# A change to a kernel

A Trainium2 kernel in Tile for eight cores. Each change is traced through the code before it is run; then its result is given, and at the end why.

## The inputs

From the reference program:

~~~python
kernel_name = 'mk_adj_preln_d2_adj_r2_c37f3e'
~~~

The reference program's inputs, by name, type and shape, before any split over the cores:

~~~text
x: bfloat16 [64, 128, 128]
adj: bfloat16 [128, 128]
L0_gnn_Wg0: bfloat16 [128, 128]
L0_gnn_bg0: bfloat16 [128]
L0_gnn_Wg1: bfloat16 [128, 128]
L0_gnn_bg1: bfloat16 [128]
L0_gnn_Wih: bfloat16 [4, 512, 128]
L0_gnn_Whh: bfloat16 [4, 512, 128]
L0_gnn_bih: bfloat16 [4, 512]
L0_gnn_bhh: bfloat16 [4, 512]
L1_gnn_W1: bfloat16 [256, 128]
L1_gnn_b1: bfloat16 [256]
L1_gnn_g1: bfloat16 [256]
L1_gnn_be1: bfloat16 [256]
L1_gnn_W2: bfloat16 [128, 256]
L1_gnn_b2: bfloat16 [128]
L1_gnn_g2: bfloat16 [128]
L1_gnn_be2: bfloat16 [128]
~~~

## The kernel

This version passes the check below. Parts that the changes do not touch are left out, as marked.

~~~python
from contextlib import ExitStack
from concourse import mybir, bass
from concourse.libnrt import (
    PhysicalAddress,
    get_dma_mask_from_physical,
    logical_to_physical_core_id,
)
BF = mybir.dt.bfloat16
F16 = mybir.dt.float16
F32 = mybir.dt.float32
I32 = mybir.dt.int32
AF = mybir.ActivationFunctionType
OP = mybir.AluOpType
ET = mybir.EngineType
NODE = 128
GROUPS = [list(range(8))]
EPS = 1e-5
RS_SEED, RS_A, RS_B = 1594953875.3161333, -2.25330519, 2.28251879
SLOT_GATE = (1, 0, 2, 3)
F_, I_, G_, O_ = range(4)
AHEAD = ("p", "q")
BON = (1500, 1200, 300, 0)
MIDB = 0
FXE = ("ACT",) * 4
XC_ENG = ("DVE", "POOL", "POOL", "POOL")
LN_SETS = ((0,), (1,), (2,), (3,))
WIN = 0
HOLD = 0.3
GAP = 0
def input_shard_spec():
    return {"x": (("core_a", "core_b", "hbm"), None, None)}
def _phys(node_id):
    return [logical_to_physical_core_id(k, node_id, trn_type="TRN2") for k in range(NODE)]
class Bank:
    def __init__(self, shy):
        self.shy, self.keep, self.slot, self.left, self.end = shy, False, None, 0, 0.0
    def __call__(self):
        return self.ap
class Op:
    pass
class Sched:
    LAT = {
# ... lines 43 to 45 left out
    def __init__(self):
        self.ops, self.writers, self.avail, self.banks = [], {}, {}, []
    def bank(self, shy=False):
        b = Bank(shy)
        self.banks.append(b)
        return b
    def op(self, eng, cost, fn, r=(), w=(), ps=(), bonus=0):
        o = Op()
        o.eng = eng if isinstance(eng, dict) else {eng: cost}
        o.fn, o.r, o.w, o.ps, o.bonus = fn, tuple(r), tuple(w), tuple(ps), bonus
        o.deps, o.users, o.ext = set(), [], 0.0
        for k in o.r:
            o.ext = max(o.ext, self.avail.get(k, 0.0))
            for d in self.writers.get(k, ()):
                o.deps.add(d)
        for b in o.ps:
            b.left += 1
        for d in o.deps:
            d.users.append(o)
        for k in o.w:
            self.writers.setdefault(k, []).append(o)
        o.idx = len(self.ops)
        self.ops.append(o)
        return o
    def lat(self, a, b):
        return self.LAT.get((a, b), 200 if a == "PE" else 160)
    def run(self, psum, t0=0.0):
        for o in reversed(self.ops):
            c = min(o.eng.values())
# ... lines 75 to 83 left out
        def place(b):
            opts = [i for i in range(8) if slots[i] is None]
            if b.shy and len(opts) < 3:
                return None
            return min(((freed[i], i) for i in opts), default=None)
# ... lines 89 to 135 left out
        for o in sorted(order, key=lambda o: (o.start, o.idx)):
            o.fn(o.on)
        self.makespan = max(free.values())
def kernel(tc, ins, outs):
    nc = tc.nc
    P = 128
    ins = {k: (v if isinstance(v, bass.AP) else v[tuple(slice(None) for _ in v.shape)]) for k, v in ins.items()}
    NG = 2
    GB = 4
    R = GB * P
    NS = 4
    SB = 2
    H = SB * P
    ENG = {"PE": nc.tensor, "ACT": nc.scalar, "DVE": nc.vector, "POOL": nc.gpsimd}
    with ExitStack() as es:
        const = es.enter_context(tc.tile_pool(name="const", bufs=1))
        psp = es.enter_context(tc.tile_pool(name="psp", bufs=1, space=bass.MemoryType.PSUM))
        psum = [psp.tile([P, 512], F32, name=f"ps{i}") for i in range(8)]
        count = [0]
        def T(shape, dt, name):
            count[0] += 1
            return const.tile(shape, dt, name=f"{name}_{count[0]}")
        xs = [T([P, GB, P], BF, "xs") for g in range(NG)]
        xsrc = ins["x"].rearrange("(g b) t d -> g t b d", g=NG)
        adj = T([P, P], BF, "adj")
        wg = [T([P, P], BF, "wg") for k in range(2)]
# ... lines 162 to 168 left out
        w2 = T([P, 2, P], BF, "w2")
        xp = [T([P, 4, P], BF, "xp") for g in range(NG)]
        wih_src = ins["L0_gnn_Wih"].rearrange("p (g m) h -> m p g h", g=4)
        whh_src = ins["L0_gnn_Whh"].rearrange("p (g m) h -> m p g h", g=4)
        for t in bg:
            nc.vector.memset(t[:], 0.0)
        nc.sync.dma_start(out=xs[0][:, 0:2], in_=xsrc[0][:, 0:2])
        nc.sync.dma_start(out=adj[:], in_=ins["adj"])
        nc.sync.dma_start(out=xs[0][:, 2:4], in_=xsrc[0][:, 2:4])
        nc.sync.dma_start(out=wg[0][:], in_=ins["L0_gnn_Wg0"])
        nc.sync.dma_start(out=bg[0][0:1, :], in_=ins["L0_gnn_bg0"].unsqueeze(0))
        nc.sync.dma_start(out=xs[1][:], in_=xsrc[1])
        nc.sync.dma_start(out=wg[1][:], in_=ins["L0_gnn_Wg1"])
        nc.sync.dma_start(out=bg[1][0:1, :], in_=ins["L0_gnn_bg1"].unsqueeze(0))
        nc.sync.dma_start(out=wih[:, 0], in_=wih_src[:, 0])
        nc.sync.dma_start(out=bihr[:], in_=ins["L0_gnn_bih"].rearrange("p (g m) -> (p g) m", g=4))
        nc.sync.dma_start(out=bhhr[:], in_=ins["L0_gnn_bhh"].rearrange("p (g m) -> (p g) m", g=4))
        for p in range(1, 4):
            nc.sync.dma_start(out=wih[:, p], in_=wih_src[:, p])
            nc.sync.dma_start(out=whh[:, p], in_=whh_src[:, p])
        nc.sync.dma_start(out=w1[:], in_=ins["L1_gnn_W1"].rearrange("(k c) d -> c k d", k=2))
        nc.sync.dma_start(out=w2[:], in_=ins["L1_gnn_W2"].rearrange("o (k c) -> o k c", k=2))
        nc.sync.dma_start(out=gbr[0:2], in_=ins["L1_gnn_g1"].rearrange("(k c) -> k c", k=2))
        nc.sync.dma_start(out=gbr[2:4], in_=ins["L1_gnn_be1"].rearrange("(k c) -> k c", k=2))
        nc.sync.dma_start(out=gbr[4:5], in_=ins["L1_gnn_g2"].unsqueeze(0))
        nc.sync.dma_start(out=gbr[5:6], in_=ins["L1_gnn_be2"].unsqueeze(0))
        for g in range(NG):
            nc.sync.dma_start(
                out=xp[g][:],
                in_=ins["x"].flatten().rearrange("(g p j d) -> g p j d", g=NG, p=P, j=4)[g],
            )
        S = Sched()
        S.avail = {
            "xs0": 2500, "adj": 2800, "xs1": 3100, "wg0": 3500, "bg0": 3800, "xs2": 4500, "xs3": 4500, "wg1": 4600, "bg1": 4900,
            "wih0": 5400, "bih": 5900, "wih1": 7000, "whh1": 7800, "wih2": 8600, "whh2": 9400,
            "wih3": 10200, "whh3": 11000, "w1": 11400, "w2": 11600, "gbr": 13000, "xp": 14500,
        }
        def mm(out, lhsT, rhs, start, stop):
            nc.tensor.matmul(out, lhsT=lhsT, rhs=rhs, start=start, stop=stop)
        def evac(e, out, in_, relu=False):
            if e == "ACT":
                nc.scalar.activation(out, in_, AF.Relu if relu else AF.Copy)
            elif relu:
                nc.vector.tensor_scalar(out, in_, 0.0, None, OP.max)
            else:
                nc.vector.tensor_copy(out, in_)
        def ev(n):
            return {"ACT": 51 + 0.833 * n, "DVE": 68 + 1.04 * n}
        def pe(n):
            return 0.5 * n + 5
        def dve(n, mode):
            return 64 + n * {1: 1.04, 2: 0.52, 4: 0.26}[mode]
        def rsqrt(S, key, out, v, n, bonus=0):
            y = T([P, n], F32, "rs_y")[:]
            t = T([P, n], F32, "rs_t")[:]
            u = T([P, n], F32, "rs_u")[:]
            q = T([P, n], F32, "rs_q")[:]
            V = nc.vector
            S.op("DVE", 71, lambda e: V.tensor_scalar(y.bitcast(I32), v.bitcast(I32), -0.5, RS_SEED, OP.mult, OP.add),
                 [key + "v"], [key + "y"], bonus=bonus)
            if n == 1:
                S.op("DVE", 73, lambda e: V.scalar_tensor_tensor(u, y, v, y, OP.mult, OP.mult),
                     [key + "y"], [key + "u"], bonus=bonus)
            else:
                S.op("DVE", 73, lambda e: V.tensor_tensor(t, y, y, OP.mult), [key + "y"], [key + "t"], bonus=bonus)
                S.op("DVE", 73, lambda e: V.tensor_tensor(u, t, v, OP.mult), [key + "t"], [key + "u"], bonus=bonus)
            S.op("DVE", 73, lambda e: V.scalar_tensor_tensor(q, u, RS_A, u, OP.add, OP.mult),
                 [key + "u"], [key + "q"], bonus=bonus)
            S.op("DVE", 73, lambda e: V.scalar_tensor_tensor(out, q, RS_B, y, OP.add, OP.mult),
                 [key + "q", key + "y"], [key + "o"], bonus=bonus)
        dummy = T([P, 1], F32, "dummy")
        warm = T([P, 512], BF, "warm")
        idf = T([P, P], F32, "idf")
        idb = T([P, P], BF, "idb")
        idb2 = T([P, P], BF, "idb2")
        idc = T([P, P], BF, "idc")
        ones = T([P, 1], BF, "ones")
        id4 = T([P, 4, P], BF, "id4")
        zg = T([P, 4, 8, 256], BF, "zg")
        msg1 = T([P, 2, 3], F32, "msg1")
        msg2 = T([P, 3], F32, "msg2")
        BIG = 1e6
        S.op("DVE", 60, lambda e: nc.vector.memset(dummy[:], 0.0), (), ["dummy"], bonus=BIG)
        S.op("ACT", 1400, lambda e: nc.scalar.activation(dummy[:], dummy[:], AF.Sigmoid), ["dummy"], (), bonus=BIG)
        S.op("DVE", 274, lambda e: nc.vector.memset(warm[:], 0.0), (), ["warm"], bonus=BIG)
        S.op("DVE", 10, lambda e: nc.vector.memset(ones[:], 1.0), (), ["ones"], bonus=BIG)
        S.op("POOL", 1100, lambda e: nc.gpsimd.memset(idf[:], 0.0), (), ["idf0"], bonus=BIG)
        S.op("POOL", 350, lambda e: nc.gpsimd.affine_select(
            out=idf[:], in_=idf[:], compare_op=OP.not_equal, fill=1.0, base=0,
            pattern=[[-1, P]], channel_multiplier=1), ["idf0"], ["idf"], bonus=BIG)
        S.op("DVE", 135, lambda e: nc.vector.tensor_copy(idb[:], idf[:]), ["idf"], ["idb"], bonus=BIG)
        S.op("DVE", 135, lambda e: nc.vector.tensor_scalar(idb2[:], idf[:], 2.0, None, OP.mult), ["idf"], ["idb2"])
        S.op("DVE", 135, lambda e: nc.vector.tensor_scalar(idc[:], idf[:], -1.0 / P, None, OP.add), ["idf"], ["idc"])
        wb = S.bank()
        wb2 = S.bank()
        def idle_mm(b, at):
            S.avail[f"t{at}"] = at
            S.op("PE", 132, lambda e: mm(b()[:, 0:256], warm[:, 0:P], warm[:, 0:256], True, True),
                 ["warm", f"t{at}"], (), [b], bonus=-1e6)
        for i in range(21):
            idle_mm(wb, 300 + 220 * i)
        for i in range(12):
            idle_mm(wb, 5000 + 330 * i)
        adjT = T([P, P], BF, "adjT")
        rs2 = T([P, 2, P], BF, "rs2")
        b1 = S.bank()
        S.op("PE", 107, lambda e: mm(b1()[:, 0:P], adj[:], idb[:], True, True), ["adj", "idb"], ["adjTp"], [b1], bonus=5000)
        S.op(ev(P), 0, lambda e: evac(e, adjT[:], b1()[:, 0:P]), ["adjTp"], ["adjT"], [b1], bonus=5000)
        S.op("DVE", 70, lambda e: nc.vector.memset(rs2[:], 0.0), (), ["rs2z"], bonus=BIG)
        b2 = S.bank()
        S.op("PE", 107, lambda e: mm(b2()[0:1, 0:P], ones[:], adjT[:], True, True), ["adjT", "ones"], ["rsp"], [b2])
        S.op("ACT", 270, lambda e: evac(e, rs2[0:1], b2()[0:1, 0:P].unsqueeze(1).to_broadcast([1, 2, P])),
             ["rsp", "rs2z"], ["rs2"], [b2])
        wT = {}
        def weights(p, src, w, early=False):
            t = T([P, 4, P], BF, f"wT{p}{src}")
            wT[p, src] = t
            b = S.bank()
            first = 1 if p == 0 else 0
            def tr(e):
                for s in range(first, 4):
                    mm(b()[:, s * P : (s + 1) * P], w[:, p, SLOT_GATE[s], :], (idb2 if s == G_ else idb)[:],
                       s == first, s == 3)
            def cp(e):
                evac(e, t[:, first:4, :].rearrange("p s m -> p (s m)"), b()[:, first * P :])
            n = (4 - first) * P
            S.op("PE", pe(n), tr, [f"w{src}h{p}" if src == "i" else f"whh{p}", "idb", "idb2"], [f"wTp{p}{src}"], [b])
            S.op(ev(n), 0, cp, [f"wTp{p}{src}"], [f"wT{p}{src}"], [b])
        biasT = T([P, 4, 4], F16, "biasT")
        gbT = T([P, 6], F32, "gbT")
        bb_ = S.bank()
        def bias_mm(e):
            mm(bb_()[:, 0:16], bihr[:], idb[0:16, 0:16], True, False)
            mm(bb_()[:, 0:16], bhhr[:], idb[0:16, 0:16], False, True)
        def bias_cp(e):
            v = bb_()[:, 0:16].rearrange("p (l g) -> p l g", g=4)
            nc.vector.tensor_copy(biasT[:, :, 1:4:2], v[:, :, 0:4:3])
            nc.vector.tensor_copy(biasT[:, :, 0], v[:, :, 1])
            nc.vector.tensor_scalar(biasT[:, :, 2], v[:, :, 2], 2.0, None, OP.mult)
        S.op("PE", 30, bias_mm, ["bih", "idb"], ["biasp"], [bb_])
        S.op("DVE", 215, bias_cp, ["biasp"], ["bias"], [bb_])
        gbb = S.bank()
        S.op("PE", 10, lambda e: mm(gbb()[:, 0:6], gbr[:], idb[0:6, 0:6], True, True), ["gbr", "idb"], ["gbp"], [gbb], bonus=-1e5)
        S.op("DVE", 71, lambda e: nc.vector.tensor_copy(gbT[:], gbb()[:, 0:6]), ["gbp"], ["gbT"], [gbb])
        xc = [T([P, GB, P], F16, "xc") for g in range(NG)]
        hT = [T([P, R], F16, "hT") for g in range(NG)]
        zT = [T([P, R], BF, "zT") for g in range(NG)]
        def bonus(s):
            return BON[s]
        def head_ln(ss):
            n = SB * len(ss)
            B = bonus(ss[0])
# ... lines 321 to 325 left out
            for i in range(n):
                s = ss[i // SB]
                x = xs[s // 2][:, 2 * (s % 2) + i % SB, :]
                S.op("DVE", 202, lambda e, i=i, x=x: nc.vector.bn_stats(st[:, i, :], x), [f"xs{s}"], [k + f"st{i}"], bonus=B)
                S.op("DVE", 75, lambda e, i=i: nc.vector.bn_aggr(mv[:, i, :], st[:, i, :]),
                     [k + f"st{i}"], [k + f"mv{i}"], bonus=B)
            S.op("DVE", 71, lambda e: nc.vector.tensor_scalar(ve[:], mv[:, :, 1], EPS, None, OP.add),
                 [k + f"mv{i}" for i in range(n)], [k + "v"], bonus=B)
            rsqrt(S, k, rstd[:], ve[:], n, bonus=B)
            for i in range(n):
# ... lines 336 to 338 left out
                c = xc[s // 2][:, 2 * (s % 2) + b, :]
                S.op(XC_ENG[s], {"DVE": 163, "POOL": 574}[XC_ENG[s]], lambda e, i=i, x=x, c=c: ENG[e].tensor_scalar(
                    c, x, mv[:, i, 0:1], None, OP.subtract), [k + f"mv{i}"], [f"xc{s}", f"xc{s}{b}"], bonus=B)
                def apply(e, i=i, s=s, b=b, c=c):
                    if e == "ACT":
                        nc.scalar.activation(h0[s][:, b, :], c, AF.Relu, scale=rstd[:, i : i + 1])
                    else:
                        nc.vector.tensor_scalar(h0[s][:, b, :], c, 0.0, rstd[:, i : i + 1], OP.max, OP.mult)
                S.op(H0_ENG[s], 0, apply, [f"xc{s}{b}", k + "o"], [f"h{s}_h0{b}"], bonus=B)
        h0 = [T([P, SB, P], BF, "h0") for s in range(NS)]
        H0_ENG = [{"DVE": 163, "ACT": 300}] * NS
        def head(s):
            B = bonus(s)
# ... lines 352 to 354 left out
            q = [S.bank() for i in range(4)]
            a1 = T([P, H], BF, "a1")
            z1 = T([P, SB, P], BF, "z1")
            u2 = T([P, SB, P], BF, "u2")
            for i in range(SB):
                S.op("PE", pe(P), lambda e, i=i: mm(q[0]()[:, blk[i]], h0[s][:, i, :], adjT[:], True, True),
                     [k + f"h0{i}", "adjT"], [k + "a"], [q[0]], bonus=B)
            S.op(ev(H), 0, lambda e: evac(e, a1[:], q[0]()[:, 0:H]), [k + "a"], [k + "b"], [q[0]], bonus=B)
# ... lines 363 to 368 left out
            def s3(e):
                for i in range(SB):
                    mm(q[2]()[:, blk[i]], z1[:, i, :], wg[1][:], i == 0, i == SB - 1)
# ... lines 372 to 376 left out
            def s4(e):
                for i in range(SB):
                    mm(q[3]()[:, blk[i]], u2[:, i, :], adjT[:], False, i == SB - 1)
# ... lines 380 to 383 left out
        def lstm_step(s, p, t, xin, n, hout, key, rk, wk):
            B = bonus(s)
# ... lines 386 to 390 left out
            def ps():
                return b().rearrange("p (s n) -> p s n", s=4)
            def pre0(e):
                mm(ps()[:, s0:4, 0:n], idb[:], biasT[:, pi, s0:4].unsqueeze(2).to_broadcast([P, m, n]), True, False)
            def pre1(e, j):
                mm(ps()[:, j, 0:n], wT[pi, "i"][:, j, :], xin, False, t == 0 and j == 3)
            def rec(e):
                for j in range(4):
                    mm(ps()[:, j, 0:n], wT[pi, "h"][:, j, :], hst[key, t - 1][:, 0:n], False, j == 3)
# ... lines 400 to 412 left out
            G = T([P, 4, n], F16, "G")
# ... lines 414 to 417 left out
            S.op("DVE", dve(n, 1), lambda e: nc.vector.scalar_tensor_tensor(
                ig[:], G[:, G_, :], -0.5, G[:, I_, :], OP.add, OP.mult), [k + "G"], [k + "ig"], bonus=B)
# ... lines 420 to 426 left out
                S.op("DVE", dve(n, 2), lambda e: nc.vector.tensor_tensor(c[:], fc[:], ig[:], OP.add),
                     [k + "fc", k + "ig"], [k + "c"], bonus=B)
# ... lines 429 to 437 left out
                S.op("DVE", dve(n, 2), lambda e: nc.vector.tensor_tensor(h[:], G[:, O_, :], th[:], OP.mult),
                     [k + "G", k + "th"], [k + "h"], bonus=B)
            else:
                def fin(e):
                    o, tt = G[:, O_, :], th[:]
                    if len(hout.shape) == 3:
                        o = o.rearrange("p (b w) -> p b w", b=hout.shape[1])
                        tt = tt.rearrange("p (b w) -> p b w", b=hout.shape[1])
                    nc.vector.tensor_tensor(hout, o, tt, OP.mult)
                S.op("DVE", dve(n, 2 if p == 1 else 1), fin, [k + "G", k + "th"], [wk], bonus=B)
        def lstm(s):
            g, b0 = s // 2, 2 * (s % 2)
            for i in range(SB):
                sl = slice((b0 + i) * P, (b0 + i + 1) * P)
                lstm_step(s, 1, 0, zT[g][:, sl], P, hT[g][:, sl], (s, 1, i), [f"zT{s}"], f"hT{s}_1")
            for p in range(2, 5):
                nw = P // p
                v = hT[g].rearrange("p (b t) -> p b t", b=GB)[:, b0 : b0 + SB, 0 : nw * p]
                v = v.rearrange("p b (w q) -> p b w q", q=p)
                for t in range(p):
                    lstm_step(s, p, t, v[:, :, :, t], SB * nw, v[:, :, :, p - 1] if t == p - 1 else None,
                              (s, p), [f"hT{s}_{p-1}"], f"hT{s}_{p}")
        AhT = T([P, P], BF, "AhT")
        w1T = T([P, 2, P], BF, "w1T")
        w2T = T([P, 2, P], BF, "w2T")
        def prep_layer1():
            V = nc.vector
            L = -1e5
            dg = T([P, P], BF, "dg")
            an = T([P, P], F32, "an")
            As = T([P, P], BF, "As")
            deg = T([P, 1], F32, "deg")
            dinv = T([P, 1], F32, "dinv")
            mones = T([P, 1], BF, "mones")
            b = S.bank()
            S.op("POOL", 40, lambda e: nc.gpsimd.memset(mones[:], -1.0), (), ["mones"], bonus=L)
            S.op("POOL", 400, lambda e: nc.gpsimd.tensor_tensor(dg[:], adj[:], idb[:], OP.mult), ["adj", "idb"], ["dg"], bonus=L)
            S.op("POOL", 400, lambda e: nc.gpsimd.tensor_tensor(an[:], adj[:], idf[:], OP.add), ["adj", "idf"], ["an"], bonus=L)
            def degree(e):
                mm(b()[:, 0:1], adj[:], ones[:], True, False)
                mm(b()[:, 0:1], adjT[:], ones[:], False, False)
                mm(b()[:, 0:1], dg[:], mones[:], False, True)
            S.op("PE", 30, degree, ["adj", "adjT", "ones", "dg", "mones"], ["csum"], [b], bonus=L)
            S.op("DVE", 70, lambda e: V.tensor_scalar(deg[:], b()[:, 0:1], 1.0, None, OP.add), ["csum"], ["degv"], [b], bonus=L)
            rsqrt(S, "deg", dinv[:], deg[:], 1, bonus=L)
            S.op("POOL", 400, lambda e: nc.gpsimd.tensor_scalar(As[:], an[:], dinv[:], float(P) ** 0.5, OP.mult, OP.mult),
                 ["an", "dego"], ["As"], bonus=L)
            b2 = S.bank()
            S.op("PE", 70, lambda e: mm(b2()[:, 0:P], As[:], idb[:], True, True), ["As", "idb"], ["AsT"], [b2], bonus=L)
            def scaled(e):
                if e == "ACT":
                    nc.scalar.activation(AhT[:], b2()[:, 0:P], AF.Copy, scale=dinv[:])
                else:
                    V.tensor_scalar(AhT[:], b2()[:, 0:P], dinv[:], None, OP.mult)
            S.op({"ACT": 251, "DVE": 258}, 0, scaled, ["AsT", "dego"], ["AhT"], [b2], bonus=L)
            for w, wt, nm in ((w1, w1T, "w1"), (w2, w2T, "w2")):
                b3 = S.bank()
                def tr(e, w=w, b3=b3):
                    for k in range(2):
                        mm(b3()[:, k * P : (k + 1) * P], w[:, k, :], idb[:], k == 0, k == 1)
                S.op("PE", 140, tr, [nm, "idb"], [nm + "p"], [b3], bonus=L)
                S.op(ev(H), 0, lambda e, wt=wt, b3=b3: evac(e, wt[:].rearrange("p k m -> p (k m)"), b3()[:, 0 : 2 * P]),
                     [nm + "p"], [nm + "T"], [b3], bonus=L)
        st1 = T([P, 2, NS, 6], F32, "st1")
        u1 = {(g, kk): S.bank() for g in range(NG) for kk in range(2)}
        us = [T([P, 2, R], F16, "us") for g in range(NG)]
        def mid(s):
            B = bonus(s) + MIDB
            g, b0 = s // 2, 2 * (s % 2)
            k = f"m{s}"
            V = nc.vector
            ss = T([P, SB], F32, "lc_ss")
            ve = T([P, SB], F32, "lc_ve")
            rstd = T([P, SB], F32, "lc_rstd")
            junk = T([P, SB, P], BF, "lc_junk")
            fx = T([P, SB, P], BF, "fx")
            ag = T([P, H], BF, "ag")
            q, q2 = S.bank(), S.bank()
            blk = [slice(i * P, (i + 1) * P) for i in range(SB)]
            S.op("PE", pe(H), lambda e: mm(q()[:, 0:H], idb[:], xc[g][:, b0 : b0 + SB, :], True, False),
                 [f"xc{s}", "idb", f"L{(s, 4)}3q"], [k + "x"], [q], bonus=B)
            def x2(e):
                for i in range(SB):
                    mm(q()[:, blk[i]], hT[g][:, (b0 + i) * P : (b0 + i + 1) * P], idc[:], False, i == SB - 1)
            S.op("PE", pe(H), x2, [f"hT{s}_4", "idc", k + "x"], [k + "y"], [q], bonus=B)
            for i in range(SB):
                S.op("ACT", 251, lambda e, i=i: nc.scalar.activation(
                    junk[:, i, :], q()[:, blk[i]], AF.Square, accum_out=ss[:, i : i + 1]), [k + "y"], [k + "ss"], [q], bonus=B)
            S.op("DVE", 73, lambda e: V.tensor_scalar(ve[:], ss[:], P * EPS, None, OP.add), [k + "ss"], [k + "v"], bonus=B)
            rsqrt(S, k, rstd[:], ve[:], SB, bonus=B)
            def apply(e):
                if e == "ACT":
                    for i in range(SB):
                        nc.scalar.activation(fx[:, i, :], q()[:, blk[i]], AF.Relu, scale=rstd[:, i : i + 1])
                else:
                    V.scalar_tensor_tensor(
                        fx[:], q()[:, 0:H].rearrange("p (b d) -> p b d", b=SB), 0.0,
                        rstd[:].unsqueeze(2).to_broadcast([P, SB, P]), OP.max, OP.mult)
            S.op({FXE[s]: {"ACT": 502, "DVE": 390}[FXE[s]]}, 0, apply, [k + "o", k + "y"], [k + "fx"], [q], bonus=B)
            def agg(e):
                for i in range(SB):
                    mm(q2()[:, blk[i]], fx[:, i, :], AhT[:], i == 0, i == SB - 1)
            S.op("PE", pe(H), agg, [k + "fx", "AhT"], [k + "g"], [q2], bonus=B)
            S.op(ev(H), 0, lambda e: evac(e, ag[:], q2()[:, 0:H]), [k + "g"], [k + "ag"], [q2], bonus=B)
            hs = slice(b0 * P, b0 * P + H)
            for kk in range(2):
                u = u1[g, kk]
                S.op("PE", pe(H), lambda e, kk=kk, u=u: mm(u()[:, hs], w1T[:, kk, :], ag[:], True, True),
                     [k + "ag", "w1T"] + ([f"m{s-1}u{kk}"] if s % 2 else []), [k + f"u{kk}"], [u], bonus=B)
            for kk in range(2):
                u = u1[g, kk]
                S.op("DVE", 332, lambda e, kk=kk, u=u: V.bn_stats(st1[:, kk, s, :], u()[:, hs]),
                     [k + f"u{kk}"], [f"st1_{s}" if s == 0 else "st1", k + f"st{kk}"], [u], bonus=B)
                S.op(ev(H), 0, lambda e, kk=kk, u=u: evac(e, us[g][:, kk, hs], u()[:, hs]),
                     [k + f"st{kk}"], (), [u], bonus=-3e5)
        def eps1():
            S.op("DVE", 70, lambda e: nc.vector.tensor_scalar(
                st1[:, :, 0, 2], st1[:, :, 0, 2], NG * R * EPS, None, OP.add), ["st1_0"], ["st1"], bonus=-1e5)
        weights(0, "i", wih, early=True)
        for ss in LN_SETS:
            head_ln(ss)
        for s in range(NS):
            head(s)
        for p in range(1, 4):
            weights(p, "i", wih)
            weights(p, "h", whh)
        for s in range(NS):
            lstm(s)
        prep_layer1()
        for s in range(NS):
            mid(s)
        for i in range(4):
            for r in range(0, 8, 2):
                S.op("POOL", 400, lambda e, i=i, r=r: nc.gpsimd.memset(zg[:, i, r : r + 2, :].bitcast(F32), 0.0), (), (), bonus=-2e5)
        S.op("POOL", 550, lambda e: nc.gpsimd.tensor_copy(id4[:], idb[:].unsqueeze(1).to_broadcast([P, 4, P])),
             ["idb"], ["id4"], bonus=-2e5)
        S.op("POOL", 40, lambda e: nc.gpsimd.memset(msg1[:], 1.0), (), ["msg1i"])
        S.op("POOL", 40, lambda e: nc.gpsimd.memset(msg2[:], 1.0), (), ["msg2i"])
        eps1()
        for i in range(24):
            idle_mm(wb2, 38000 + 300 * i)
        for kk in range(2):
            S.op("DVE", 75, lambda e, kk=kk: nc.vector.bn_aggr(msg1[:, kk, 1:3], st1[:, kk].rearrange("p g s -> p (g s)")),
                 ["st1", "msg1i"], ["msg1"])
        with tc.manual_schedule(engines={ET.PE, ET.Activation, ET.DVE, ET.Pool}):
            S.run(psum)
        print("phase 1 estimate", S.makespan)
        yps, zps = psum[0:2], psum[2:6]
        def idle(n, out):
            for i in range(n):
                mm(out[:, 0:256], warm[:, 0:P], warm[:, 0:256], True, True)
        gat1 = T([P, 8, 2, 3], F32, "gat1")
        with tc.collective(replica_groups=GROUPS, shared_outs=[gat1[:]], sems=2) as cc:
            inc = cc.remote_dma_broadcast_einops(
                gat1[:], msg1[:], remote_sem=cc.sems[0], local_sem=cc.sems[1], repeat="R p h f -> S p R h f"
            )
            cc.wait_inc(cc.sems[0], inc, acquire=[gat1[:]])
            cc.wait_inc(cc.sems[1], nc.gpsimd.remote_dma_broadcast_local_sem_inc, acquire_for_writing=[msg1[:]],
                        block_collective=True)
        def rsqrt_times(out, v, y, g, n):
            u, q, yg = T([P, n], F32, "ru"), T([P, n], F32, "rq"), T([P, n], F32, "ryg")
            V = nc.vector
            V.tensor_scalar(y.bitcast(I32), v.bitcast(I32), -0.5, RS_SEED, OP.mult, OP.add)
            for k in range(n):
                V.scalar_tensor_tensor(u[:, k : k + 1], y[:, k : k + 1], v[:, k : k + 1], y[:, k : k + 1], OP.mult, OP.mult)
            V.tensor_tensor(yg[:], y, g, OP.mult)
            V.scalar_tensor_tensor(q[:], u[:], RS_A, u[:], OP.add, OP.mult)
            V.scalar_tensor_tensor(out, q[:], RS_B, yg[:], OP.add, OP.mult)
        mv1 = T([P, 2, 2], F32, "mv1")
        a1 = T([P, 2], F32, "a1c")
        pb1 = T([P, 2], F32, "pb1")
        y1 = T([P, 2], F32, "y1")
        h1 = [T([P, 2, R], BF, "h1") for g in range(NG)]
        y16 = [T([P, R], F16, "y16") for g in range(NG)]
        st2 = T([P, NG, 6], F32, "st2")
        beB = T([P, P], F32, "beB")
        ORDER = {ET.PE, ET.Activation, ET.DVE}
        with tc.manual_schedule(engines=ORDER):
            V = nc.vector
            idle(16, yps[0])
            V.tensor_copy(beB[:], gbT[:, 5:6].to_broadcast([P, P]))
            for k in range(2):
                V.bn_aggr(mv1[:, k, :], gat1[:, :, k, :])
            rsqrt_times(a1[:], mv1[:, :, 1], y1[:], gbT[:, 0:2], 2)
            for k in range(2):
                V.scalar_tensor_tensor(
                    pb1[:, k : k + 1], a1[:, k : k + 1], mv1[:, k, 0:1], gbT[:, 2 + k : 3 + k], OP.mult, OP.subtract)
            for g in range(NG):
                for k in range(2):
                    V.tensor_scalar(h1[g][:, k, :], us[g][:, k, :], a1[:, k : k + 1], pb1[:, k : k + 1], OP.mult, OP.max)
            for g in range(NG):
                for k in range(2):
                    mm(yps[g][:], w2T[:, k, :], h1[g][:, k, :], k == 0, k == 1)
            for g in range(NG):
                V.bn_stats(st2[:, g, :], yps[g][:])
                if g == 0:
                    V.tensor_scalar(st2[:, 0, 2:3], st2[:, 0, 2:3], NG * R * EPS, None, OP.add)
                nc.scalar.activation(y16[g][:], yps[g][:], AF.Copy)
            V.bn_aggr(msg2[:, 1:3], st2[:].rearrange("p g s -> p (g s)"))
        gat2 = T([P, 8, 3], F32, "gat2")
        with tc.collective(replica_groups=GROUPS, shared_outs=[gat2[:]], sems=2) as cc:
            inc = cc.remote_dma_broadcast_einops(
                gat2[:], msg2[:], remote_sem=cc.sems[0], local_sem=cc.sems[1], repeat="R p f -> S p R f"
            )
            cc.wait_inc(cc.sems[0], inc, acquire=[gat2[:]])
            cc.wait_inc(cc.sems[1], nc.gpsimd.remote_dma_broadcast_local_sem_inc, acquire_for_writing=[msg2[:]],
                        block_collective=True)
        mv2 = T([P, 2], F32, "mv2")
        a2 = T([P, 1], F32, "a2")
        y2 = T([P, 1], F32, "y2")
        mB = T([P, P], F32, "mB")
        bb = T([P, P], BF, "bb")
        diag = T([P, P], F16, "diag")
        z = [T([P, 2, P], BF, "z") for i in range(4)]
        with tc.manual_schedule(engines=ORDER):
            for i in range(4):
                g, j0 = i // 2, 2 * (i % 2)
                mm(zps[i][:, 0:H], idb[:], xp[g][:, j0 : j0 + 2, :], True, False)
                for j in range(2):
                    mm(zps[i][:, j * P : (j + 1) * P], hT[g][:, j0 + j : R : 4], idb[:], False, False)
            idle(6, yps[1])
            V.bn_aggr(mv2[:], gat2[:].rearrange("p r f -> p (r f)"))
            rsqrt_times(a2[:], mv2[:, 1:2], y2[:], gbT[:, 4:5], 1)
            V.tensor_copy(mB[:], mv2[:, 0:1].to_broadcast([P, P]))
            V.tensor_scalar(diag[:], idb[:], a2[:], None, OP.mult)
            V.scalar_tensor_tensor(bb[:], mB[:], a2[:], beB[:], OP.mult, OP.subtract, reverse1=True)
            for i in range(4):
                g, j0 = i // 2, 2 * (i % 2)
                for j in range(2):
                    mm(zps[i][:, j * P : (j + 1) * P], y16[g][:, j0 + j : R : 4], diag[:], False, False)
                mm(zps[i][:, 0:H], bb[:], id4[:, 0:2, :], False, True)
                evac("ACT" if i % 2 == 0 else "DVE", z[i][:], zps[i][:, 0:H].rearrange("p (j d) -> p j d", j=2))
        out_v = outs[0][:, :, :].flatten().rearrange("(r g p h f) -> g h p r f", r=8, g=NG, p=P, h=2)
        for i in range(4):
            nc.sync.dma_start(out=out_v[i // 2, i % 2][:, 0, :], in_=z[i][:].rearrange("p j d -> p (j d)"))
        same = _phys(0) == _phys(1)
        with tc.collective(replica_groups=GROUPS, shared_outs=[zg[:]], sems=4) as cc:
            for arm in tc.SwitchCoreId([ET.Pool], n=NODE if same else 4 * NODE):
                phys = _phys(arm.node_id_4 & 1)
                me = phys.index(arm.pa.phys)
                rank, root = me % 8, phys[me - me % 8]
                if rank:
                    pa = PhysicalAddress.from_phys(root)
                    for i in range(4):
                        cc.remote_dma(
                            zg[:, i, rank, :], z[i][:].rearrange("p j d -> p (j d)"), remote_sem=cc.sems[i], pid=pa.pnc,
                            routing_id=pa.rid, dma_engine_mask=get_dma_mask_from_physical(arm.pa.phys, root),
                        )
                else:
                    cc.wait_entry_barrier(synchronizes=[zg[:]])
            for arm in tc.SwitchCoreId([ET.Pool], n=NODE if same else 4 * NODE):
                phys = _phys(arm.node_id_4 & 1)
                me = phys.index(arm.pa.phys)
                if me % 8 == 0:
                    total = sum(
                        get_dma_mask_from_physical(phys[me + k], arm.pa.phys).bit_count() for k in range(1, 8)
                    )
                    for i in range(4):
                        cc.wait_inc(cc.sems[i], total, acquire=[zg[:, i]])
        for i in range(4):
            nc.sync.dma_start(out=out_v[i // 2, i % 2][:, 1:8, :], in_=zg[:, i, 1:8, :])
~~~

## The check

Each version is built for the chip and then run in the instruction-level simulator with its race detector on. The run must end, and the outputs must be finite and agree with the reference within bounds. A version can fail by a data race, a semaphore race, a deadlock, NaN or inf, wrong values, a read of memory that it has not written, or a refusal by the build. The simulator fills memory that was never written with NaN and refuses most reads of bytes that still belong to an earlier tile. Tile gives a tile its slot at its first write; tiles of one tag take their slots in the order in which the code first writes them, while other ready work may be reordered; a deadlock over slots is found when the kernel is built. The race detector takes semaphore waits and drains, with what follows from them, as order. Queue order serves between TensorE's matmuls and transposes, except in the row-tile case below; on another engine it does not order a compute instruction's write after an earlier compute instruction's read, whatever the distance. It also counts as data races, when nothing orders them, two engines on one PSUM bank and 32-partition quadrant, reads included; two matmuls from different row tiles of one tiling mode into one bank and quadrant; and two Pool instructions in which different Q7 cores both read or both write the same 16 partitions, the cores being counted from each operand's start partition. A wait on an engine's compute instruction covers its earlier compute instructions. Most reads of SBUF or PSUM bytes last written under another tensor's name are refused, padding included.

## Change 1, to the kernel above

~~~diff
--- before.py
+++ after.py
@@ -244,7 +244,10 @@
         idc = T([P, P], BF, "idc")
         ones = T([P, 1], BF, "ones")
         id4 = T([P, 4, P], BF, "id4")
-        zg = T([P, 4, 8, 256], BF, "zg")
+        zg1 = T([P, 8, 256], BF, "zg1")
+        zg2 = T([P, 8, 512], BF, "zg2")
+        xg = T([P, 8, 256], F16, "xg")
+        yg = T([P, 8, 256], F16, "yg")
         msg1 = T([P, 2, 3], F32, "msg1")
         msg2 = T([P, 3], F32, "msg2")
         BIG = 1e6
@@ -566,9 +569,10 @@
         prep_layer1()
         for s in range(NS):
             mid(s)
-        for i in range(4):
-            for r in range(0, 8, 2):
-                S.op("POOL", 400, lambda e, i=i, r=r: nc.gpsimd.memset(zg[:, i, r : r + 2, :].bitcast(F32), 0.0), (), (), bonus=-2e5)
+        for t in (xg, yg, zg1, zg2):
+            for r in range(0, 8, 1 if t is zg2 else 2):
+                S.op("POOL", 400, lambda e, t=t, r=r: nc.gpsimd.memset(
+                    t[:, r : r + (1 if t is zg2 else 2), :].bitcast(F32), 0.0), (), (), bonus=-2e5)
         S.op("POOL", 550, lambda e: nc.gpsimd.tensor_copy(id4[:], idb[:].unsqueeze(1).to_broadcast([P, 4, P])),
              ["idb"], ["id4"], bonus=-2e5)
         S.op("POOL", 40, lambda e: nc.gpsimd.memset(msg1[:], 1.0), (), ["msg1i"])
@@ -582,10 +586,17 @@
         with tc.manual_schedule(engines={ET.PE, ET.Activation, ET.DVE, ET.Pool}):
             S.run(psum)
         print("phase 1 estimate", S.makespan)
-        yps, zps = psum[0:2], psum[2:6]
+        yps, zps, eps_, xps = psum[0:2], psum[2:4], psum[4:8], psum[6]
+        ORDER = {ET.PE, ET.Activation, ET.DVE}
         def idle(n, out):
             for i in range(n):
                 mm(out[:, 0:256], warm[:, 0:P], warm[:, 0:256], True, True)
+        def arms():
+            same = _phys(0) == _phys(1)
+            for arm in tc.SwitchCoreId([ET.Pool], n=NODE if same else 4 * NODE):
+                phys = _phys(arm.node_id_4 & 1)
+                me = phys.index(arm.pa.phys)
+                yield arm, phys[me - me % 8 : me - me % 8 + 8], me % 8
         gat1 = T([P, 8, 2, 3], F32, "gat1")
         with tc.collective(replica_groups=GROUPS, shared_outs=[gat1[:]], sems=2) as cc:
             inc = cc.remote_dma_broadcast_einops(
@@ -595,104 +606,142 @@
             cc.wait_inc(cc.sems[1], nc.gpsimd.remote_dma_broadcast_local_sem_inc, acquire_for_writing=[msg1[:]],
                         block_collective=True)
         def rsqrt_times(out, v, y, g, n):
-            u, q, yg = T([P, n], F32, "ru"), T([P, n], F32, "rq"), T([P, n], F32, "ryg")
+            u, q, yg_ = T([P, n], F32, "ru"), T([P, n], F32, "rq"), T([P, n], F32, "ryg")
             V = nc.vector
             V.tensor_scalar(y.bitcast(I32), v.bitcast(I32), -0.5, RS_SEED, OP.mult, OP.add)
             for k in range(n):
                 V.scalar_tensor_tensor(u[:, k : k + 1], y[:, k : k + 1], v[:, k : k + 1], y[:, k : k + 1], OP.mult, OP.mult)
-            V.tensor_tensor(yg[:], y, g, OP.mult)
+            V.tensor_tensor(yg_[:], y, g, OP.mult)
             V.scalar_tensor_tensor(q[:], u[:], RS_A, u[:], OP.add, OP.mult)
-            V.scalar_tensor_tensor(out, q[:], RS_B, yg[:], OP.add, OP.mult)
+            V.scalar_tensor_tensor(out, q[:], RS_B, yg_[:], OP.add, OP.mult)
         mv1 = T([P, 2, 2], F32, "mv1")
         a1 = T([P, 2], F32, "a1c")
-        pb1 = T([P, 2], F32, "pb1")
+        pb1 = [T([P, 1], F32, "pb1") for k in range(2)]
         y1 = T([P, 2], F32, "y1")
         h1 = [T([P, 2, R], BF, "h1") for g in range(NG)]
-        y16 = [T([P, R], F16, "y16") for g in range(NG)]
         st2 = T([P, NG, 6], F32, "st2")
-        beB = T([P, P], F32, "beB")
-        ORDER = {ET.PE, ET.Activation, ET.DVE}
+        beB = T([P, P], BF, "beB")
+        ng2 = T([P, 1], F32, "ng2")
+        xq = T([P, 256], F16, "xq")
+        yq = T([P, 2, P], F16, "yq")
+        def rows(out, g, j0, nj, last):
+            mm(out, idb[:], xp[g][:, j0 : j0 + nj, :], True, False)
+            for j in range(nj):
+                mm(out[:, j * P : (j + 1) * P], hT[g][:, j0 + j : R : 4], idb[:], False, False)
+            mm(out, beB[:], id4[:, 0:nj, :], False, last)
         with tc.manual_schedule(engines=ORDER):
             V = nc.vector
-            idle(16, yps[0])
             V.tensor_copy(beB[:], gbT[:, 5:6].to_broadcast([P, P]))
+            V.tensor_scalar(ng2[:], gbT[:, 4:5], -1.0, None, OP.mult)
+            rows(xps[:, 0:256], 0, 0, 2, True)
+            nc.scalar.activation(xq[:], xps[:, 0:256], AF.Copy)
+            for g in range(NG):
+                rows(zps[g][:], g, 0, 4, False)
+            idle(8, yps[0])
             for k in range(2):
                 V.bn_aggr(mv1[:, k, :], gat1[:, :, k, :])
             rsqrt_times(a1[:], mv1[:, :, 1], y1[:], gbT[:, 0:2], 2)
             for k in range(2):
                 V.scalar_tensor_tensor(
-                    pb1[:, k : k + 1], a1[:, k : k + 1], mv1[:, k, 0:1], gbT[:, 2 + k : 3 + k], OP.mult, OP.subtract)
+                    pb1[k][:], a1[:, k : k + 1], mv1[:, k, 0:1], gbT[:, 2 + k : 3 + k], OP.mult, OP.subtract)
             for g in range(NG):
                 for k in range(2):
-                    V.tensor_scalar(h1[g][:, k, :], us[g][:, k, :], a1[:, k : k + 1], pb1[:, k : k + 1], OP.mult, OP.max)
+                    V.tensor_scalar(h1[g][:, k, :], us[g][:, k, :], a1[:, k : k + 1], pb1[k][:], OP.mult, OP.max)
             for g in range(NG):
                 for k in range(2):
                     mm(yps[g][:], w2T[:, k, :], h1[g][:, k, :], k == 0, k == 1)
-            for g in range(NG):
-                V.bn_stats(st2[:, g, :], yps[g][:])
-                if g == 0:
-                    V.tensor_scalar(st2[:, 0, 2:3], st2[:, 0, 2:3], NG * R * EPS, None, OP.add)
-                nc.scalar.activation(y16[g][:], yps[g][:], AF.Copy)
+                for k in range(2 * (1 - g)):
+                    mm(eps_[3][:, 0:256], w2T[:, k, :], h1[0][:, k, :].rearrange("p (q j) -> p j q", j=4)[:, 0:2, :],
+                       k == 0, k == 1)
+            V.bn_stats(st2[:, 0, :], yps[0][:])
+            nc.scalar.activation(yq[:], eps_[3][:, 0:256].rearrange("p (j q) -> p j q", j=2), AF.Copy)
+            V.tensor_scalar(st2[:, 0, 2:3], st2[:, 0, 2:3], NG * R * EPS, None, OP.add)
+            V.bn_stats(st2[:, 1, :], yps[1][:])
             V.bn_aggr(msg2[:, 1:3], st2[:].rearrange("p g s -> p (g s)"))
         gat2 = T([P, 8, 3], F32, "gat2")
-        with tc.collective(replica_groups=GROUPS, shared_outs=[gat2[:]], sems=2) as cc:
+        mv2 = T([P, 2], F32, "mv2")
+        na2 = T([P, 1], F32, "na2")
+        y2 = T([P, 1], F32, "y2")
+        diag = T([P, P], F16, "diag")
+        yc = [T([P, 4, P], F16, "yc") for g in range(NG)]
+        z = [T([P, 4, P], BF, "z") for g in range(NG)]
+        PART = ((1, 5), (5, 8))
+        yx = [T([P, b - a, 2, P], F16, "yx") for a, b in PART]
+        zx = [T([P, b - a, 2, P], BF, "zx") for a, b in PART]
+        with tc.collective(replica_groups=GROUPS, shared_outs=[gat2[:], xg[:], yg[:], zg1[:], zg2[:]], sems=8) as cc:
+            s_gat, s_loc, s_x, s_y, s_z1, s_z2, s_lx, s_ly = cc.sems
+            def send(arm, chip, dst, src, sem, local=None):
+                pa = PhysicalAddress.from_phys(chip[0])
+                cc.remote_dma(dst, src, remote_sem=sem, pid=pa.pnc, routing_id=pa.rid, local_sem=local,
+                              dma_engine_mask=get_dma_mask_from_physical(arm.pa.phys, chip[0]))
+            def total(chip):
+                return sum(get_dma_mask_from_physical(c, chip[0]).bit_count() for c in chip[1:])
+            for arm, chip, rank in arms():
+                if rank:
+                    send(arm, chip, xg[:, rank, :], xq[:], s_x, s_lx)
+                    send(arm, chip, yg[:, rank, :], yq[:].rearrange("p j q -> p (j q)"), s_y, s_ly)
+                else:
+                    cc.wait_entry_barrier(synchronizes=[xg[:], yg[:], zg1[:], zg2[:]])
+                    cc.wait_inc(s_x, total(chip), acquire=[xg[:]])
+                    cc.wait_inc(s_y, total(chip), acquire=[yg[:]])
             inc = cc.remote_dma_broadcast_einops(
-                gat2[:], msg2[:], remote_sem=cc.sems[0], local_sem=cc.sems[1], repeat="R p f -> S p R f"
+                gat2[:], msg2[:], remote_sem=s_gat, local_sem=s_loc, repeat="R p f -> S p R f"
             )
-            cc.wait_inc(cc.sems[0], inc, acquire=[gat2[:]])
-            cc.wait_inc(cc.sems[1], nc.gpsimd.remote_dma_broadcast_local_sem_inc, acquire_for_writing=[msg2[:]],
+            cc.wait_inc(s_gat, inc, acquire=[gat2[:]])
+            cc.wait_inc(s_loc, nc.gpsimd.remote_dma_broadcast_local_sem_inc, acquire_for_writing=[msg2[:]],
                         block_collective=True)
-        mv2 = T([P, 2], F32, "mv2")
-        a2 = T([P, 1], F32, "a2")
-        y2 = T([P, 1], F32, "y2")
-        mB = T([P, P], F32, "mB")
-        bb = T([P, P], BF, "bb")
-        diag = T([P, P], F16, "diag")
-        z = [T([P, 2, P], BF, "z") for i in range(4)]
-        with tc.manual_schedule(engines=ORDER):
-            for i in range(4):
-                g, j0 = i // 2, 2 * (i % 2)
-                mm(zps[i][:, 0:H], idb[:], xp[g][:, j0 : j0 + 2, :], True, False)
-                for j in range(2):
-                    mm(zps[i][:, j * P : (j + 1) * P], hT[g][:, j0 + j : R : 4], idb[:], False, False)
-            idle(6, yps[1])
-            V.bn_aggr(mv2[:], gat2[:].rearrange("p r f -> p (r f)"))
-            rsqrt_times(a2[:], mv2[:, 1:2], y2[:], gbT[:, 4:5], 1)
-            V.tensor_copy(mB[:], mv2[:, 0:1].to_broadcast([P, P]))
-            V.tensor_scalar(diag[:], idb[:], a2[:], None, OP.mult)
-            V.scalar_tensor_tensor(bb[:], mB[:], a2[:], beB[:], OP.mult, OP.subtract, reverse1=True)
-            for i in range(4):
-                g, j0 = i // 2, 2 * (i % 2)
-                for j in range(2):
-                    mm(zps[i][:, j * P : (j + 1) * P], y16[g][:, j0 + j : R : 4], diag[:], False, False)
-                mm(zps[i][:, 0:H], bb[:], id4[:, 0:2, :], False, True)
-                evac("ACT" if i % 2 == 0 else "DVE", z[i][:], zps[i][:, 0:H].rearrange("p (j d) -> p j d", j=2))
-        out_v = outs[0][:, :, :].flatten().rearrange("(r g p h f) -> g h p r f", r=8, g=NG, p=P, h=2)
-        for i in range(4):
-            nc.sync.dma_start(out=out_v[i // 2, i % 2][:, 0, :], in_=z[i][:].rearrange("p j d -> p (j d)"))
-        same = _phys(0) == _phys(1)
-        with tc.collective(replica_groups=GROUPS, shared_outs=[zg[:]], sems=4) as cc:
-            for arm in tc.SwitchCoreId([ET.Pool], n=NODE if same else 4 * NODE):
-                phys = _phys(arm.node_id_4 & 1)
-                me = phys.index(arm.pa.phys)
-                rank, root = me % 8, phys[me - me % 8]
+            with tc.manual_schedule(engines=ORDER):
+                for i in range(4):
+                    n = 512 if i < 3 else 256
+                    if i == 3:
+                        idle(14, eps_[3][:, 256:512])
+                    mm(eps_[i][:, 0:n], idb[:], xg[:, 1 + 2 * i : min(3 + 2 * i, 8), :], True, False)
+                V.bn_aggr(mv2[:], gat2[:].rearrange("p r f -> p (r f)"))
+                for g in range(NG):
+                    nc.scalar.activation(yc[g][:], yps[g][:].rearrange("p (q j) -> p j q", j=4), AF.Identity,
+                                         bias=mv2[:, 0:1], scale=-1.0)
+                rsqrt_times(na2[:], mv2[:, 1:2], y2[:], ng2[:], 1)
+                V.tensor_scalar(diag[:], idb[:], na2[:], None, OP.mult)
+                def center(i):
+                    a, b = PART[i]
+                    V.tensor_scalar(yx[i][:].rearrange("p r j q -> p (r j q)"), yg[:, a:b, :].rearrange("p r f -> p (r f)"),
+                                    mv2[:, 0:1], -1.0, OP.subtract, OP.mult)
+                center(0)
+                for g in range(NG):
+                    for j in range(4):
+                        mm(zps[g][:, j * P : (j + 1) * P], yc[g][:, j, :], diag[:], False, j == 3)
+                def extra(i):
+                    for r in range(*PART[i]):
+                        e, c = eps_[(r - 1) // 2], (r - 1) % 2
+                        for j in range(2):
+                            mm(e[:, (2 * c + j) * P : (2 * c + j + 1) * P], yx[i][:, r - PART[i][0], j, :], diag[:], False,
+                               j == 1 and (c == 1 or r == 7))
+                def out_x(e, b, i, a, n):
+                    evac(e, zx[i][:, a : a + n], eps_[b][:, 0 : n * 256].rearrange("p (r j d) -> p r j d", r=n, j=2))
+                extra(0)
+                evac("ACT", z[0][:], zps[0][:].rearrange("p (j d) -> p j d", j=4))
+                evac("DVE", z[1][:], zps[1][:].rearrange("p (j d) -> p j d", j=4))
+                center(1)
+                extra(1)
+                out_x("ACT", 0, 0, 0, 2)
+                out_x("DVE", 1, 0, 2, 2)
+                out_x("ACT", 2, 1, 0, 2)
+                out_x("DVE", 3, 1, 2, 1)
+            for arm, chip, rank in arms():
                 if rank:
-                    pa = PhysicalAddress.from_phys(root)
-                    for i in range(4):
-                        cc.remote_dma(
-                            zg[:, i, rank, :], z[i][:].rearrange("p j d -> p (j d)"), remote_sem=cc.sems[i], pid=pa.pnc,
-                            routing_id=pa.rid, dma_engine_mask=get_dma_mask_from_physical(arm.pa.phys, root),
-                        )
+                    n = get_dma_mask_from_physical(arm.pa.phys, chip[0]).bit_count()
+                    cc.wait_inc(s_lx, n, acquire_for_writing=[xq[:]], block_collective=True)
+                    cc.wait_inc(s_ly, n, acquire_for_writing=[yq[:]], block_collective=True)
+                    send(arm, chip, zg1[:, rank, :], z[0][:, 2:4, :].rearrange("p j d -> p (j d)"), s_z1)
+                    send(arm, chip, zg2[:, rank, :], z[1][:].rearrange("p j d -> p (j d)"), s_z2)
                 else:
-                    cc.wait_entry_barrier(synchronizes=[zg[:]])
-            for arm in tc.SwitchCoreId([ET.Pool], n=NODE if same else 4 * NODE):
-                phys = _phys(arm.node_id_4 & 1)
-                me = phys.index(arm.pa.phys)
-                if me % 8 == 0:
-                    total = sum(
-                        get_dma_mask_from_physical(phys[me + k], arm.pa.phys).bit_count() for k in range(1, 8)
-                    )
-                    for i in range(4):
-                        cc.wait_inc(cc.sems[i], total, acquire=[zg[:, i]])
-        for i in range(4):
-            nc.sync.dma_start(out=out_v[i // 2, i % 2][:, 1:8, :], in_=zg[:, i, 1:8, :])
+                    cc.wait_inc(s_z1, total(chip), acquire=[zg1[:]])
+                    cc.wait_inc(s_z2, total(chip), acquire=[zg2[:]])
+        out_g = outs[0][:, :, :].flatten().rearrange("(r g p f) -> g p r f", r=8, g=NG, p=P)
+        with tc.manual_schedule(engines={ET.SP}):
+            for g in range(NG):
+                nc.sync.dma_start(out=out_g[g][:, 0, :], in_=z[g][:].rearrange("p j d -> p (j d)"))
+            for i, (a, b) in enumerate(PART):
+                nc.sync.dma_start(out=out_g[0][:, a:b, 0:256], in_=zx[i][:].rearrange("p r j d -> p r (j d)"))
+            nc.sync.dma_start(out=out_g[0][:, 1:8, 256:512], in_=zg1[:, 1:8, :])
+            nc.sync.dma_start(out=out_g[1][:, 1:8, :], in_=zg2[:, 1:8, :])
~~~

### Trace

1. Hunks in order.
 - `zg` [P,4,8,256] becomes `zg1` [P,8,256], `zg2` [P,8,512], `xg` and `yg` [P,8,256] F16.
 - The Pool memsets now clear these four tiles.
 - Banks: `yps` = psum[0:2], `zps` = psum[2:4], `eps_` = psum[4:8], and `xps` = psum[6], which is also `eps_[2]`. `arms()` is added.
 - Middle section: `rows` builds the residual, `xq` and `yq` are made, `pb1` is split, and `y16` goes.
 - The last two collectives become one with 8 semaphores. It holds two core switches and a compute section with `yc`, `yx`, `zx` and `z`.
 - The output DMAs use `out_g` in an SP manual schedule.

2. Memsets. Is every byte covered? `xg`, `yg`, `zg1`: r = 0,2,4,6, slice [P,2,256] of 2-byte elements, as F32 [P,2,128]. `zg2`: r = 0..7, [P,1,512] as F32 [P,1,256]. All rows are written under their own names, so a non-root core reads zeros. Every operand starts at partition 0, so the Q7 split is the same each time. Closed. Growth is about 11 KiB per partition against 208 KiB usable; the total cannot be formed, since tiles are made in omitted lines.

3. `rows(xps[:, 0:256], 0, 0, 2, True)`: the first matmul starts with 256 columns of `xp[0][:, 0:2]`. Two blocks add `hT[0][:, j:512:4]`, and `beB` against `id4[:, 0:2]` stops the group. out[q, j, d] gains be[d], since `beB[k, m]` = be[k] and `id4` selects k = d. `beB` comes from `gbT` at the head of the DVE order and `id4` from Pool in phase 1. ACT reads the bank into `xq`.
 For `zps[g]`, nj = 4 gives 512 columns, one bank, and the group stays open. Does anything clear its bits before the closing adds? `idle(8, yps[0])` touches psum[0]; later starts touch psum[0], [1] and [4..7]. The Trainium skill's PSUM page confines a `first_mm` clear to the bank it writes, so banks 2 and 3 keep their bits.

4. `yq`. For g = 0, `range(2 * (1 - g))` gives k = 0,1; for g = 1 it is empty. The moving operand `"p (q j) -> p j q"`, sliced 0:2, is [P,2,128] with q step 4, into 256 columns of psum[7], start at k = 0 and stop at k = 1. ACT copies them to `yq[p, j, q]`. Token 4q+j agrees with `xp`'s p,j layout and with `hT[g][:, j0 + j : R : 4]`.
 DVE reads psum[0] then psum[1] while ACT reads psum[7], so there is no shared bank. The `pb1` split changes only the holder of each [P,1] value. EPS is still added to stats slot 2 of g = 0 before `bn_aggr`.

5. Psum[7] again. `idle(14, eps_[3][:, 256:512])` starts groups in columns 256:512 and clears the whole bank's bits. Is a partial sum lost? The `yq` group has ended, and its ACT read must precede the write: the same tile is tracked per bank, so Tile orders PE after ACT despite the different columns. The next matmul, i = 3, starts columns 0:256 after the idles. Nothing starts in the bank afterwards. Psum[6] is similarly overwritten only after the `xq` read. Closed.

6. Loop over `xg`: i = 0 takes rows 1:3, i = 1 rows 3:5, i = 2 rows 5:7, i = 3 row 7:8 with n = 256. All sizes match. `extra(0)` covers r = 1..4, banks 0,0,1,1 with c = 0,1,0,1. `extra(1)` covers r = 5,6 in bank 2 and r = 7 in bank 3 with c = 0. Stops fall at r = 2, 4, 6, 7, each the last matmul of its bank. Evacuations: bank 0 to `zx[0][:, 0:2]`, bank 1 to `[:, 2:4]`, bank 2 to `zx[1][:, 0:2]`, bank 3 to `[:, 2:3]`. Every `zx` row is written.

7. Signs. `yc` = -y + mean. `ng2` = -g2, so `na2` = -g2·rstd, and `diag` carries it. The product is (y - mean)·g2·rstd; be is already in `rows`. `center` gives (y - mean)·(-1), the same sign. On the root, do `mv2` and `na2` fit another rank's y? They come from `gat2`, gathered from all eight cores, and `a1`, `pb1` come from `gat1`, also global, so any constant offset in y is common. F16 for `xq` and `yc` resembles the former `y16`. Pointer operands are F32 [P,1] and legal; the ACT read of psum with step 4 is element-aligned. The ScalarE page lists identity among the filler functions in every set, so no missing table entry is implied.

8. Engine order in the late section. PE: four `xg` starts, `zps` adds, `extra(0)`, `extra(1)`. DVE: aggregate, `na2`, `diag`, `center(0)`, z[1], `center(1)`, two `out_x`. ACT: two `yc`, z[0], two `out_x`. Can PE and DVE wait on each other? z[1] needs the `zps` adds, which need `yc` and `diag`, both earlier. `extra(1)` needs `center(1)`, which follows z[1] on DVE and needs only `yg`. No cycle. DVE and ACT both read `yps`, but `yc` needs `mv2`, which follows `bn_stats` through `msg2`. The final evacuations use different banks.

9. First switch. A non-root core sends `xq` on `s_x` and `yq` on `s_y`; the root does `wait_entry_barrier` and waits `total(chip)`, seven mask counts, on each. Every sender's contribution is in the full total, so no subset can meet it; the two streams have separate semaphores. Does the root block its peers? It delays its own `gat2` broadcast until both arrive, yet those sends need only collective entry and values from before `gat2`. No cycle.
 Remote writes to the root's receive tiles come after its memsets: all five destinations are in `shared_outs`, and the barrier names the four that are cleared. `gat2` is absent from that list but has no local writer; its broadcast and `s_gat` wait keep the earlier form.

10. Local waits. Non-root cores wait `s_lx` and `s_ly` for `bit_count()` of the one mask used. Could the local increment differ from that count? The remote totals use one per engine in the mask; the broadcast uses its own constant. The Trainium skill does not say what `remote_dma` posts locally, so this remains a builder unknown, as does a `block_collective` wait in a rank-dependent arm. The root sends nothing and waits on neither. If the count is one per engine, the sources are correctly released.

11. Second switch and outputs. z[0][:, 2:4] (256) goes to `zg1[:, rank]`, z[1] (512) to `zg2[:, rank]`. The root waits full totals with `acquire` on whole tiles before the SP reads. Sources carry no local semaphore, but nothing overwrites `z`. `out_g` splits (r g p f) with f = 512. Row 0 comes from z[0] and z[1]. Rows 1:5 and 5:8, columns 0:256 of g = 0, come from `zx`; columns 256:512 from `zg1`; g = 1 from `zg2`. The slices are disjoint and cover everything; dtype is BF as before. SP order holds no DMA ahead of something that another engine needs first.
 `rsqrt_times` renames its local to `yg_`, so the outer `yg` is untouched.

12. Weighing. Layout, signs, accumulation bits, engine order and arrival waits all close. The riskiest new access is the root's PE read of `xg`, closed by `cc.wait_inc(s_x, total(chip), acquire=[xg[:]])`, with the bank 7 reuse closed by Tile's bank tracking. The remaining risk is the increment behind `s_lx` and `s_ly`, which would surface as a hang or semaphore complaint. The forecast is a pass.

Verdict before the run: it passes the check (chance of passing: 73 in 100).

### Result

The version passed the check.

## Why change 1 passed

A near version read memory that it had not written, or went out of bounds:

~~~text
concourse.bass_interp.WorkerFailure: Worker process crashed during simulation: 1 (exit code 1), 2 (exit code 1), 3 (exit code 1), 4 (exit code 1), 5 (exit code 1), 6 (exit code 1), 8 (exit code 1)
Worker 1 raised RuntimeError: Attempt to read data for sbuf tensor yx_381_1453 (id: 385) accessed memory that's uninitialized
(The other workers' errors are in this exception's `raised`, and on stderr.)
~~~

From that version to this one (the hunks that bear on the fault; 5 others are left out):

~~~diff
--- before.py
+++ after.py
@@ -703,30 +707,30 @@
                     V.tensor_scalar(yx[i][:].rearrange("p r j q -> p (r j q)"), yg[:, a:b, :].rearrange("p r f -> p (r f)"),
                                     mv2[:, 0:1], -1.0, OP.subtract, OP.mult)
+                center(0)
                 for g in range(NG):
                     for j in range(4):
                         mm(zps[g][:, j * P : (j + 1) * P], yc[g][:, j, :], diag[:], False, j == 3)
-                for r in range(1, 8):
-                    i = 0 if r < 5 else 1
-                    e, c = eps_[(r - 1) // 2], (r - 1) % 2
-                    for j in range(2):
-                        mm(e[:, (2 * c + j) * P : (2 * c + j + 1) * P], yx[i][:, r - PART[i][0], j, :], diag[:], False,
-                           j == 1 and (c == 1 or r == 7))
+                def extra(i):
+                    for r in range(*PART[i]):
+                        e, c = eps_[(r - 1) // 2], (r - 1) % 2
+                        for j in range(2):
+                            mm(e[:, (2 * c + j) * P : (2 * c + j + 1) * P], yx[i][:, r - PART[i][0], j, :], diag[:], False,
+                               j == 1 and (c == 1 or r == 7))
                 def out_x(e, b, i, a, n):
                     evac(e, zx[i][:, a : a + n], eps_[b][:, 0 : n * 256].rearrange("p (r j d) -> p r j d", r=n, j=2))
-                center(0)
+                extra(0)
                 evac("ACT", z[0][:], zps[0][:].rearrange("p (j d) -> p j d", j=4))
                 evac("DVE", z[1][:], zps[1][:].rearrange("p (j d) -> p j d", j=4))
                 center(1)
+                extra(1)
                 out_x("ACT", 0, 0, 0, 2)
                 out_x("DVE", 1, 0, 2, 2)
                 out_x("ACT", 2, 1, 0, 2)
                 out_x("DVE", 3, 1, 2, 1)
-            out_g = outs[0][:, :, :].flatten().rearrange("(r g p f) -> g p r f", r=8, g=NG, p=P)
-            for g in range(NG):
-                nc.sync.dma_start(out=out_g[g][:, 0, :], in_=z[g][:].rearrange("p j d -> p (j d)"))
-            for i, (a, b) in enumerate(PART):
-                nc.sync.dma_start(out=out_g[0][:, a:b, 0:256], in_=zx[i][:].rearrange("p r j d -> p r (j d)"))
             for arm, chip, rank in arms():
                 if rank:
+                    n = get_dma_mask_from_physical(arm.pa.phys, chip[0]).bit_count()
+                    cc.wait_inc(s_lx, n, acquire_for_writing=[xq[:]], block_collective=True)
+                    cc.wait_inc(s_ly, n, acquire_for_writing=[yq[:]], block_collective=True)
                     send(arm, chip, zg1[:, rank, :], z[0][:, 2:4, :].rearrange("p j d -> p (j d)"), s_z1)
                     send(arm, chip, zg2[:, rank, :], z[1][:].rearrange("p j d -> p (j d)"), s_z2)
~~~

The order of `center(i)` and its matmuls is where this could most easily have broken. Inside `manual_schedule(engines=ORDER)` the tile `yx[i]` gets its bytes only from `center(i)`, so that call has to stand before the matmuls that read `yx[i]`. Here `center(0)` stands before the `zps` adds and before `extra(0)`, and `center(1)` stands immediately before `extra(1)`. `extra(0)` takes r = 1 to 4 and reads only `yx[0]`; `extra(1)` takes r = 5 to 7 and reads only `yx[1]`.

The near version ran one loop `for r in range(1, 8)` over both tiles, and only afterwards called `center(0)` and, later, `center(1)`. Traced in code order, its matmuls met `yx` with no earlier writer to depend on, so nothing held TensorE back. The message names `yx_381_1453` as uninitialized; which of the two `yx` tiles that is, it does not say. The rule comes from the message and the check: a tile must be written before the read that the code places first.

The listed workers are 1 to 6 and 8; the others' errors are not printed. The other printed edits concern local semaphores and output order, the five hunks left out are not shown, and this message says nothing about any of them.

On a chip. No chip run of this version is shown, and a pass in the simulator leaves that open.

The trace in hindsight. The forecast was right. Step 8 came nearest, listing each engine's order and saying that "`extra(1)` needs `center(1)`", though it asked about cycles, did not pair `center(0)` with `extra(0)`, and never named a read before a write as the danger. It is false where it says that `center(1)` "needs only `yg`": the call also reads `mv2[:, 0:1]`, which DVE makes earlier, so its finding of no cycle stands. Step 12 ranked "the root's PE read of `xg`" riskiest; the near run shows the more delicate point was `yx`.

Step 9 is false in "the root does `wait_entry_barrier` and waits" and "It delays its own `gat2` broadcast until both arrive": `cc.wait_inc(s_x, ...)` and the `s_y` one lack `block_collective=True`, so they execute nothing there and hold later accesses of `xg` and `yg`, not the `gat2` broadcast. Its no-cycle finding stands.

Steps 10 and 12 left the `s_lx` and `s_ly` counts as a builder unknown; the pass settles that doubt for the simulator.

To carry over. When a change splits work into a producing helper and a consuming loop inside a manual schedule, check for each tile that the producing call stands in the code before the first read of that tile.
